# A change to a kernel

A Trainium2 kernel in raw Bass. Each change is traced through the code before it is run; then its result is given, and at the end why.

## The inputs

The reference program's inputs, by name, type and shape:

~~~text
L0_attn_x: float32 [4, 1024, 256]
L0_attn_w_q: float32 [256, 256]
L0_attn_w_k: float32 [256, 64]
L0_attn_w_v: float32 [256, 64]
L0_attn_w_o: float32 [256, 256]
L0_attn_attn_norm_w: float32 [256]
L0_attn_moe_norm_w: float32 [256]
L0_attn_gate_w: float32 [256, 8]
L0_attn_w1: float32 [8, 256, 128]
L0_attn_w3: float32 [8, 256, 128]
L0_attn_w2: float32 [8, 128, 256]
L0_ffn_gate_w: float32 [704, 256]
L0_ffn_up_w: float32 [704, 256]
L0_ffn_down_w: float32 [256, 704]
L0_ffn_gate_s: float32 [704]
L0_ffn_up_s: float32 [704]
L0_ffn_down_s: float32 [256]
~~~

## The kernel

This version passes the check below. Parts that the changes do not touch are left out, as marked.

~~~python
from contextlib import ExitStack
import numpy as np
import concourse.bass as bass
from concourse import mybir
P = 128
F32 = mybir.dt.float32
F32R = mybir.dt.float32r
BF16 = mybir.dt.bfloat16
ALU = mybir.AluOpType
ACT = mybir.ActivationFunctionType
AX_X = mybir.AxisListType.X
B, L, D = 4, 1024, 256
NH, NKV, HD = 16, 4, 16
NE, INTER = 8, 128
FI = 704
EPS = 1e-5
SCALE = HD ** -0.5
ROPE_BASE = 10000.0
TILES = L // P
CH = 512
CHUNKS = L // CH
CT = CH // P
KD = D // P
FM = -(-FI // P)
FIP = FM * P
GH = NH // NKV
QK = (NH + NKV) * HD
QKV = QK + NKV * HD
NEG = -1e30
TERMS = [(0, 0), (0, 1), (1, 0), (1, 1), (0, 2), (2, 0)]
SROWS = len(TERMS) * HD
MROWS = 3
QH = NH // 2
VW = 32
def smax_units(c):
    units = []
    for qt in range(c * CT, (c + 1) * CT):
        for k0 in range(0, (qt + 1) * P, CH):
            kn = min(CH, (qt + 1) * P - k0)
            n = min(GH, CH // kn)
            units += [(qt, list(range(j, j + n)), k0, kn) for j in range(0, GH, n)]
    return units
def attention_plan():
    plan = [("max", 0, 0, u) for u in range(len(smax_units(0)))]
    first = [("max", 0, 1, u) for u in range(len(smax_units(1)))]
# ... lines 46 to 65 left out
    plan.append(("value", NKV - 1, CHUNKS - 1, CHUNKS * CT - 1))
    plan.append(("turn", NKV - 1, CHUNKS - 1))
    return plan
class Count:
    def __init__(self, sem, per, base=0):
        self.sem, self.per, self.base = sem, per, base
    def at(self, b, k):
        return b * self.per + (k + self.base)
def build(nc, x, w_q, w_k, w_v, w_o, attn_w, moe_w, gate_w, w1, w3, w2,
          fg_w, fu_w, fd_w, fg_s, fu_s, fd_s, cos2, sin2, out):
    plan = attention_plan()
    units = [smax_units(c) for c in range(CHUNKS)]
    order = {}
    for step in plan:
        order[step] = sum(1 for s in order if s[0] == step[0])
    N_MAX, N_STEP = sum(1 for s in plan if s[0] == "max"), sum(1 for s in plan if s[0] == "score")
    N_HALF = NKV * CHUNKS
    spare = {s: n for n, s in enumerate(s for s in plan if s[0] in ("max", "mrow", "turn"))}
    N_SPARE = len(spare)
    ctx = ExitStack()
    with ctx:
        def sb(name, shape, dt):
            return ctx.enter_context(nc.sbuf_tensor(name, shape, dt))
        def sem(name):
            return ctx.enter_context(nc.semaphore(name))
        def count(name, per, base=0):
            return Count(sem(name), per, base)
        def pair(name, shape):
            return [sb(name + "_hi", shape, F32R), sb(name + "_lo", shape, F32R)]
# ... lines 95 to 100 left out
        fgate = pair("fgate", [P, KD, FIP])
        fup = pair("fup", [P, KD, FIP])
        fdown = pair("fdown", [P, FM, D])
        scale_g = sb("scale_g", [P, FM], F32)
        scale_u = sb("scale_u", [P, FM], F32)
# ... lines 106 to 122 left out
        xnT = pair("xnT", [P, KD, L])
        gsil = sb("gsil", [P, TILES, D], F32)
        vt = sb("vt", [P, TILES, NKV, VW], F32)
# ... lines 126 to 138 left out
        def shared(*stages):
            made, sizes = [], []
            for stage in stages:
                with ExitStack() as here:
                    got, size = [], 0
                    for name, shape, dt in stage:
                        got.append(here.enter_context(nc.sbuf_tensor(name, shape, dt)))
                        size += int(np.prod(shape[1:])) * (2 if dt == BF16 else 4)
                made.append(got)
                sizes.append(size)
            ctx.enter_context(nc.sbuf_tensor("hold_" + stages[0][0][0], [P, max(sizes)], mybir.dt.uint8))
            return made
        ((stage_w,), (qs, ks), (aoT_hi, aoT_lo, x1, hm, lgT, sgm, gu_hi, gu_lo)) = shared(
            [("stage_w", [P, 4, 2048], F32)],
            [("qs", [P, NH, L], BF16), ("ks", [P, NKV, L], BF16)],
            [("aoT_hi", [P, KD, CH], F32R), ("aoT_lo", [P, KD, CH], F32R), ("x1", [P, TILES, D], F32),
             ("hm", [P, CT, D], F32), ("lgT", [NE, CHUNKS, CH], F32), ("sgm", [P, 2, CH], F32),
             ("gu_hi", [P, 3, CH], F32R), ("gu_lo", [P, 3, CH], F32R)])
        ((pexp,), (xn, sgf, hd_hi, hd_lo)) = shared(
            [("pexp", [P, 4, 2, CH], F32)],
            [("xn", [P, CT, D], F32), ("sgf", [P, 2, CH], F32),
             ("hd_hi", [P, 2, CH], F32R), ("hd_lo", [P, 2, CH], F32R)])
# ... lines 161 to 167 left out
        aoT, gu, hd, hmT = [aoT_hi, aoT_lo], [gu_hi, gu_lo], [hd_hi, hd_lo], [hmT_hi, hmT_lo]
        ps_spare = ctx.enter_context(nc.psum_tensor("ps_spare", [P, 2, 512], F32))
        ps_main = ctx.enter_context(nc.psum_tensor("ps_main", [P, 4, 512], F32))
        ps_acc = ctx.enter_context(nc.psum_tensor("ps_acc", [P, 2, 512], F32))
# ... lines 172 to 186 left out
        xlo_done = count("xlo_done", CHUNKS)
# ... lines 188 to 194 left out
        fg_ps = count("fg_ps", CHUNKS * FM)
        fu_ps = count("fu_ps", CHUNKS * FM)
        fsil_done = count("fsil_done", CHUNKS * FM)
        fh_done = count("fh_done", CHUNKS * FM)
        fhi_done = count("fhi_done", CHUNKS * FM)
        flo_done = count("flo_done", CHUNKS * FM)
        fd_ps = count("fd_ps", CHUNKS * FM)
        gsil_done = count("gsil_done", CHUNKS)
# ... lines 203 to 205 left out
        ones_done = count("ones_done", 1)
        mrow_in = [count(f"mrow_in{c}", 16 * NKV) for c in range(CHUNKS)]
        st_ps = count("st_ps", 2 * N_STEP)
        exp_done = count("exp_done", 2 * N_STEP)
        N_DIAG = NKV * CHUNKS * CT
        tri_done = count("tri_done", 2 * N_DIAG)
        pv_done = count("pv_done", N_STEP)
        ot_done = count("ot_done", N_HALF)
# ... lines 214 to 232 left out
        N_EX = CHUNKS * NE
# ... lines 234 to 242 left out
        fin_done = count("fin_done", 2 * CHUNKS, 1)
# ... lines 244 to 246 left out
        DCHAIN, PCHAIN = DCHAIN_PER, PCHAIN_PER
# ... lines 248 to 260 left out
        LOADS = {"wqkv": 3, "fgate": 1, "fup": 1, "fdown": 3, "wo": 1, "wgate": 1,
                 "wg1": KD, "wu3": KD, "wd2": 1}
        SLOT_OF = {name: n % 4 for n, (name, *_) in enumerate(staged)}
        ds_b = ao[:, 0, :]
        def landed(name):
            n = [s[0] for s in staged].index(name)
            return 16 * sum(LOADS[staged[m][0]] for m in range(n % 4, n + 1, 4))
        def flat(t):
            return t[:, :, :].rearrange("p a b -> p (a b)") if len(t.shape) == 3 else \
                t[:, :, :, :].rearrange("p a b c -> p (a b c)")
        def turned(half, src):
            views = []
            for k in range(KD):
                i, o = src[:, k * QKV:(k + 1) * QKV], half[:, k, :]
                for a in range(2):
                    c = slice(a * P, (a + 1) * P)
                    views.append((o[:, c].rearrange("p (r h) -> p r h", r=HD), i[:, c].rearrange("p (h r) -> p r h", r=HD)))
                c = slice(NH * HD, QK)
                views.append((o[:, c].rearrange("p (r h) -> p r h", r=HD), i[:, c].rearrange("p (h r) -> p r h", r=HD)))
                views.append((o[:, QK:QKV], i[:, QK:QKV]))
            return views
        def blocks(t):
            return (t[:, 0:NH * HD].rearrange("p (a r h) -> p a r h", a=2, r=HD),
                    t[:, NH * HD:QK].rearrange("p (a r h) -> p a r h", a=1, r=HD))
        def wait_apart(eng, sem, value):
            value = eng.to_reg(value)
            eng.wait_ge(consts, 1)
            eng.wait_ge(sem, value)
# ... lines 289 to 340 left out
            def load_x(b, n, load):
                if n < 2 * TILES:
                    wait_apart(sp, x_used.sem, x_used.at(b, n + 1))
                if load >= 3 * TILES:
                    b, load = b + 1, load - 3 * TILES
                i = load % TILES
                sp.dma_start(xr[:, n % 4, :], x_v[bass.ds(b, 1), :, i, :].rearrange("a p d -> (a p) d")
                             if not isinstance(b, int) else x_v[b, :, i, :]).then_inc(x_in[n % 4].sem, 16)
# ... lines 349 to 386 left out
        def _(pool):
# ... lines 388 to 394 left out
            def link(ins):
                n[0] += 1
                ins.then_inc(pchain0, 1)
                pool.wait_ge(pchain0, n[0])
# ... lines 399 to 418 left out
            def body(b):
                k = [0]
                def link(ins):
                    k[0] += 1
                    ins.then_inc(pchain, 1)
                    wait_apart(pool, pchain, b * PCHAIN + k[0])
                for c in range(CHUNKS):
# ... lines 426 to 429 left out
                    link(nc.gpsimd.tensor_tensor(nmr[:, t], mv[:, t, 0], rstd[:, t], ALU.mult))
                    nc.gpsimd.tensor_scalar(nmr[:, t], nmr[:, t], -1.0, None, ALU.mult).then_inc(rstd_done.sem, 1)
                    link(nc.gpsimd.tensor_tensor(ptmp[:, 4:8], rstd[:, t], rstd[:, t], ALU.mult))
                    link(nc.gpsimd.tensor_tensor(ptmp[:, 4:8], ptmp[:, 4:8], mv[:, t, 1], ALU.mult))
                    link(nc.gpsimd.tensor_scalar(ptmp[:, 4:8], ptmp[:, 4:8], EPS, None, ALU.add))
                    nc.gpsimd.tensor_tensor(ratt[:, t], ptmp[:, 4:8], half_neg[:, 0:CT], ALU.pow)\
                        .then_inc(ratt_done.sem, 1)
                def rope(i):
                    pool.wait_ge(qkv_out.sem, qkv_out.at(b, i + 1))
                    if i >= 2:
                        pool.wait_ge(parts_done.sem, parts_done.at(b, i - 1))
                    cos = cos_t[:, i, :].rearrange("p (a r h) -> p a r h", a=1, h=1)
                    for o, s in zip(blocks(ra[:, i % 2, :]), blocks(qk[:, i % 2, :])):
                        last = nc.gpsimd.tensor_tensor(o, s, cos.to_broadcast(list(o.shape)), ALU.mult)
                    last.then_inc(ra_done.sem, 1)
                pool.wait_ge(w_lo_done, len(staged))
                pool.wait_ge(fin_done.sem, fin_done.at(b, 0))
                wait_apart(pool, out_sem.sem, out_sem.at(b, 0))
                wait_apart(pool, ratt_done.sem, ratt_done.at(b, CHUNKS))
                nc.gpsimd.memset(ks[SROWS:SROWS + MROWS, :, :], 1.0).then_inc(ones_done.sem, 1)
                wait_apart(pool, ones_done.sem, ones_done.at(b, 1))
                for j in range(CHUNKS * FM):
                    if j < TILES:
                        rope(j)
                    pool.wait_ge(fhi_done.sem, fhi_done.at(b, j + 1))
                    if j >= 2:
                        pool.wait_ge(fd_ps.sem, fd_ps.at(b, j - 1))
                    nc.gpsimd.tensor_tensor(hd_lo[:, j % 2, :], sgf[:, j % 2, :], hd_hi[:, j % 2, :].bitcast(F32),
                                            ALU.subtract).then_inc(flo_done.sem, 1)
                d = 0
                for s in plan:
                    if s[0] == "score" and s[3] >= s[2] * CT:
                        for pr in range(2):
                            n = 2 * order[s] + pr
                            wait_apart(pool, exp_done.sem, exp_done.at(b, n + 1))
                            v = pexp[:, n % 4, :, 0:P]
                            nc.gpsimd.affine_select(out=v, in_=v, compare_op=ALU.is_ge, fill=0.0, base=0,
                                                    pattern=[[0, 2], [1, P]], channel_multiplier=-1)\
                                .then_inc(tri_done.sem, 1)
                            d += 1
                for c in range(CHUNKS):
# ... lines 471 to 486 left out
        def _(act):
# ... lines 488 to 501 left out
            def body(b):
                for c in range(CHUNKS):
                    act.wait_ge(xt_ps.sem, xt_ps.at(b, c + 1))
                    nc.scalar.activation(xnT[0][:, :, c * CH:(c + 1) * CH], ps_main[:, 2 * c:2 * c + 2, :], ACT.Copy)\
                        .then_inc(xhi_done.sem, 1)
                def take_qkv(i):
                    act.wait_ge(qkv_ps.sem, qkv_ps.at(b, i + 1))
                    if i >= 2:
                        act.wait_ge(parts_done.sem, parts_done.at(b, i - 1))
                    if i % CT == 0:
                        act.wait_ge(ratt_done.sem, ratt_done.at(b, i // CT + 1))
                    nc.scalar.activation(qk[:, i % 2, :], ps_spare[:, 0, 0:QK], ACT.Copy, scale=ratt[:, i:i + 1])
                    nc.scalar.activation(vt[:, i, :, 0:HD],
                                         ps_spare[:, 0, QK:QKV].rearrange("p (h e) -> p h e", e=HD),
                                         ACT.Copy, scale=ratt[:, i:i + 1]).then_inc(qkv_out.sem, 1)
                def take_parts(i):
                    act.wait_ge(parts_ps.sem, parts_ps.at(b, i + 1))
                    t = slice(i * P, (i + 1) * P)
                    v = ps_spare[:, 1, :].bitcast(BF16).rearrange("p (a t) -> p a t", a=8)
                    nc.scalar.activation(qkT[:, 0:7, t], v[:, 0:7, :], ACT.Copy)
                    nc.scalar.activation(qkT[0:NKV * HD, 7, t], v[0:NKV * HD, 7, :], ACT.Copy)\
                        .then_inc(parts_out.sem, 1)
                def ffn_tail(c):
                    act.wait_ge(fd_ps.sem, fd_ps.at(b, (c + 1) * FM))
                    nc.scalar.activation(gsil[:, c * CT:(c + 1) * CT, :].rearrange("p t d -> p (t d)"),
                                         ps_acc[:, :, :].rearrange("p a n -> p (a n)"), ACT.Silu)\
                        .then_inc(gsil_done.sem, 1)
                take_qkv(0)
                for j in range(CHUNKS * FM):
                    c, m = divmod(j, FM)
                    if j + 1 < TILES:
                        take_qkv(j + 1)
                    act.wait_ge(fg_ps.sem, fg_ps.at(b, j + 1))
                    if j >= 2:
                        act.wait_ge(flo_done.sem, flo_done.at(b, j - 1))
                    nc.scalar.activation(sgf[:, j % 2, :], ps_main[:, j % 2, :], ACT.Silu, scale=scale_g[:, m:m + 1])\
                        .then_inc(fsil_done.sem, 1)
                    act.wait_ge(fh_done.sem, fh_done.at(b, j + 1))
                    if j >= 2:
                        act.wait_ge(fd_ps.sem, fd_ps.at(b, j - 1))
                    nc.scalar.activation(hd_hi[:, j % 2, :], sgf[:, j % 2, :], ACT.Copy).then_inc(fhi_done.sem, 1)
                    if 1 <= j <= TILES:
                        take_parts(j - 1)
                    if m == FM - 1:
                        ffn_tail(c)
                for s in plan:
                    if s[0] == "score":
                        _, g, c, kt = s
                        q0 = max(0, kt - c * CT) * P
                        w = CH - q0
                        for pr in range(2):
                            n = 2 * order[s] + pr
                            act.wait_ge(st_ps.sem, st_ps.at(b, n + 1))
                            if order[s] >= 2:
                                act.wait_ge(pv_done.sem, pv_done.at(b, order[s] - 1))
                            nc.scalar.activation(pexp[:, n % 4, :, 0:w], ps_main[:, 2 * pr:2 * pr + 2, 0:w], ACT.Exp,
                                                 scale=SCALE).then_inc(exp_done.sem, 1)
                    if s[0] == "value" and s[3] == (s[2] + 1) * CT - 1:
                        _, g, c, kt = s
                        h = g * CHUNKS + c
                        act.wait_ge(pv_done.sem, pv_done.at(b, order[s] + 1))
                        if h >= 2:
                            act.wait_ge(max_ps.sem, max_ps.at(b, spare[("turn", g - 1, c)] + 1))
                        nc.scalar.activation(ot[:, h % 2, :], ps_acc[:, h % 2, :], ACT.Copy).then_inc(ot_done.sem, 1)
                for c in range(CHUNKS):
                    act.wait_ge(aot_ps.sem, aot_ps.at(b, c + 1))
# ... lines 568 to 597 left out
        def _(dve):
# ... lines 599 to 625 left out
            def body(b):
                k = [0]
                def link(ins, wait=None):
                    k[0] += 1
                    ins.then_inc(dchain, 1)
                    if wait:
                        wait(dve, dchain, b * DCHAIN + k[0])
                    else:
                        dve.wait_ge(dchain, b * DCHAIN + k[0])
                def got_x(n):
                    dve.wait_ge(x_in[n % 4].sem, x_in[n % 4].at(b, 16 * (n // 4 + 1)))
                def stats(c):
                    for t in range(CT):
                        got_x(c * CT + t)
                        last = nc.vector.bn_stats(st6[:, t, :], xr[:, t, :])
                    link(last, wait_apart)
                    for t in range(CT):
                        last = nc.vector.bn_aggr(mv[:, c * CT + t, :], st6[:, t, :])
                    last.then_inc(st_done.sem, 1)
                def normalise(c):
                    dve.wait_ge(rstd_done.sem, rstd_done.at(b, c + 1))
                    if c:
                        dve.wait_ge(xt_ps.sem, xt_ps.at(b, c))
                    for t in range(CT):
                        i = c * CT + t
                        last = nc.vector.tensor_scalar(xn[:, t, :], xr[:, t, :], rstd[:, i:i + 1], nmr[:, i:i + 1],
                                                       ALU.mult, ALU.add)
                        last.then_inc(x_used.sem, 1)
                    return last
                def low(c):
                    dve.wait_ge(xhi_done.sem, xhi_done.at(b, c + 1))
                    t = slice(c * CH, (c + 1) * CH)
                    nc.vector.tensor_tensor(xnT[1][:, :, t], ps_main[:, 2 * c:2 * c + 2, :],
                                            xnT[0][:, :, t].bitcast(F32), ALU.subtract).then_inc(xlo_done.sem, 1)
                stats(0)
                normalise(0)
# ... lines 662 to 664 left out
                low(1)
                def rope(i):
                    s = i % 2
                    sn = sin_t[:, i, :].rearrange("p (a e two h) -> p a e two h", a=1, two=2, h=1)
                    if i:
                        dve.wait_ge(parts_done.sem, parts_done.at(b, i))
                    dve.wait_ge(qkv_out.sem, qkv_out.at(b, i + 1))
                    for dst, src in zip(blocks(rb[:, :]), blocks(qk[:, s, :])):
                        dst, src = (v.rearrange("p a (e two) h -> p a e two h", two=2) for v in (dst, src))
                        for o in range(2):
                            d = dst[:, :, :, o, :]
                            last = nc.vector.tensor_tensor(d, src[:, :, :, 1 - o, :],
                                                           sn[:, :, :, o, :].to_broadcast(list(d.shape)), ALU.mult)
                    link(last)
                    dve.wait_ge(ra_done.sem, ra_done.at(b, i + 1))
                    link(nc.vector.tensor_tensor(ra[:, s, :], ra[:, s, :], rb[:, :], ALU.add))
                    if i >= 2:
                        dve.wait_ge(parts_ps.sem, parts_ps.at(b, i - 1))
                    link(nc.vector.tensor_copy(parts[:, s, 0, :], ra[:, s, :]))
                    link(nc.vector.tensor_tensor(rb[:, :], ra[:, s, :], parts[:, s, 0, :], ALU.subtract))
                    link(nc.vector.tensor_copy(parts[:, s, 1, :], rb[:, :]))
                    nc.vector.tensor_tensor(parts[:, s, 2, :], rb[:, :], parts[:, s, 1, :], ALU.subtract)\
                        .then_inc(parts_done.sem, 1)
                for j in range(CHUNKS * FM):
                    if j < TILES:
                        rope(j)
                    m = j % FM
                    dve.wait_ge(fu_ps.sem, fu_ps.at(b, j + 1))
                    dve.wait_ge(fsil_done.sem, fsil_done.at(b, j + 1))
                    nc.vector.scalar_tensor_tensor(out=sgf[:, j % 2, :], in0=ps_main[:, 2 + j % 2, :],
                                                   scalar=scale_u[:, m:m + 1], in1=sgf[:, j % 2, :],
                                                   op0=ALU.mult, op1=ALU.mult).then_inc(fh_done.sem, 1)
                for s in plan:
                    if s[0] == "max":
                        _, g, c, u = s
                        qt, heads, k0, kn = units[c][u]
# ... lines 701 to 720 left out
                    elif s[0] == "mrow":
                        _, g, c = s
                        dve.wait_ge(max_ps.sem, max_ps.at(b, spare[s] + 1))
                        if g:
                            dve.wait_ge(mrow_in[c].sem, mrow_in[c].at(b, 16 * g))
                        nc.vector.tensor_copy(mrow[:, c, :],
                                              ps_spare[0:GH * MROWS, spare[s] % 2, :].bitcast(BF16)[:, 0:CH])\
# ... lines 728 to 738 left out
                                o, src[:, t, :, 0:HD],
                                rden[:, t, :].rearrange("p (j a) -> p j a", a=1).to_broadcast([P, GH, HD]), ALU.mult)
                        last.then_inc(max_used.sem, 1)
                for c in range(CHUNKS):
                    dve.wait_ge(aohi_done.sem, aohi_done.at(b, c + 1))
                    nc.vector.tensor_tensor(aoT[1][:, :, :], ps_main[:, 2 * c:2 * c + 2, :],
                                            aoT[0][:, :, :].bitcast(F32), ALU.subtract).then_inc(aolo_done.sem, 1)
                    for u in range(2):
# ... lines 747 to 755 left out
                        v = x1[:, i:i + 2, :].rearrange("p t d -> p (t d)")
                        nc.vector.tensor_tensor(v, v, ps_acc[:, u, :], ALU.add).then_inc(x1_done.sem, 1)
                        dve.wait_ge(x1_done.sem, x1_done.at(b, 2 * c + u + 1))
                        nc.vector.bn_stats(st6[:, 2 * u, :], x1[:, i, :])
# ... lines 760 to 777 left out
                def wide(v):
                    return v.rearrange("p (t a) -> p t a", a=1).to_broadcast([P, CT, NE])
# ... lines 780 to 842 left out
        def _(pe):
            def three(out_ap, a, bb, a_sel, b_sel, ks, first=True, last=True):
                todo = [(k, x, y) for k in ks for x, y in ((0, 0), (0, 1), (1, 0))]
                for n, (k, x, y) in enumerate(todo):
                    ins = nc.tensor.matmul(out_ap, a_sel(a[x], k), b_sel(bb[y], k), start=first and n == 0,
                                           stop=last and n == len(todo) - 1, skip_group_check=True)
                return ins
            pe.wait_ge(consts, 5)
            pe.wait_ge(w_lo_done, 4)
            def body(b):
                for c in range(CHUNKS):
# ... lines 854 to 860 left out
                    last.then_inc(xt_ps.sem, 1)
                def project(i):
                    if i % CT == 0:
                        pe.wait_ge(xlo_done.sem, xlo_done.at(b, i // CT + 1))
                    if i:
                        pe.wait_ge(qkv_out.sem, qkv_out.at(b, i))
                    three(ps_spare[:, 0, 0:QKV], xnT, wqkv, lambda t, k: t[:, k, i * P:(i + 1) * P],
                          lambda t, k: t[:, k, :], range(KD)).then_inc(qkv_ps.sem, 1)
                def turn_parts(i):
                    pe.wait_ge(parts_done.sem, parts_done.at(b, i + 1))
                    if i:
                        pe.wait_ge(parts_out.sem, parts_out.at(b, i))
                    o = ps_spare[:, 1, :].bitcast(BF16)
                    for p in range(3):
                        for h in range(2):
                            nc.tensor.transpose(o[:, (2 * p + h) * P:(2 * p + h + 1) * P],
                                                parts[:, i % 2, p, h * P:(h + 1) * P], identb[:, :])
                        row = p % 2 * NKV * HD
                        last = nc.tensor.transpose(o[row:row + NKV * HD, (6 + p // 2) * P:(7 + p // 2) * P],
                                                   parts[:, i % 2, p, NH * HD:QK], identb[:, :])
                    last.then_inc(parts_ps.sem, 1)
                def down(j):
                    c, m = divmod(j, FM)
                    pe.wait_ge(flo_done.sem, flo_done.at(b, j + 1))
                    if m == 0:
                        if c == 0:
                            pe.wait_ge(fin_done.sem, fin_done.at(b, 0))
                        else:
                            pe.wait_ge(gsil_done.sem, gsil_done.at(b, c))
                    for t in range(CT):
                        o = ps_acc[:, t // 2, t % 2 * D:(t % 2 + 1) * D]
                        ins = three(o, hd, fdown, lambda a, k: a[:, j % 2, t * P:(t + 1) * P],
                                    lambda a, k: a[:, m, :], [0], first=(m == 0 and t % 2 == 0), last=(m == FM - 1))
                    ins.then_inc(fd_ps.sem, 1)
                project(0)
                for j in range(CHUNKS * FM):
                    c, m = divmod(j, FM)
                    x_of = lambda t, k: t[:, k, c * CH:(c + 1) * CH]
                    w_of = lambda t, k: t[:, k, m * P:(m + 1) * P]
                    if j >= 2:
                        pe.wait_ge(fsil_done.sem, fsil_done.at(b, j - 1))
                    three(ps_main[:, j % 2, :], fgate, xnT, w_of, x_of, range(KD)).then_inc(fg_ps.sem, 1)
                    if j + 1 < TILES:
                        project(j + 1)
                    if j >= 2:
                        pe.wait_ge(fh_done.sem, fh_done.at(b, j - 1))
                    elif j == 0:
                        pe.wait_ge(xlo_done.sem, xlo_done.at(b, CHUNKS))
                    three(ps_main[:, 2 + j % 2, :], fup, xnT, w_of, x_of, range(KD)).then_inc(fu_ps.sem, 1)
                    if j:
                        down(j - 1)
                    if 1 <= j <= TILES:
                        turn_parts(j - 1)
                down(CHUNKS * FM - 1)
                loaded = set()
                def bank_free(s):
                    n = spare[s]
                    if n == 0:
                        pe.wait_ge(parts_out.sem, parts_out.at(b, TILES))
                    elif n >= 2:
                        pe.wait_ge(max_used.sem, max_used.at(b, n - 1))
                for s in plan:
                    if s[0] == "max":
                        _, g, c, u = s
                        if (g * GH // QH, c) not in loaded:
# ... lines 926 to 946 left out
                            ins = nc.tensor.transpose(o[:, t * P:(t + 1) * P],
                                                      mpart[:, c, t, :, :].rearrange("p n j -> p (n j)"), identb[:, :])
                        ins.then_inc(max_ps.sem, 1)
                    elif s[0] == "score":
                        _, g, c, kt = s
                        q0 = max(c * CH, kt * P)
                        w = (c + 1) * CH - q0
                        if order[s] == 0:
                            pe.wait_ge(ones_done.sem, ones_done.at(b, 1))
                        if kt == 0:
                            pe.wait_ge(mrow_in[c].sem, mrow_in[c].at(b, 16 * (g + 1)))
                        for pr in range(2):
                            n = 2 * order[s] + pr
                            if n >= 2:
                                pe.wait_ge(exp_done.sem, exp_done.at(b, n - 1))
                            elif n == 0:
                                pe.wait_ge(fh_done.sem, fh_done.at(b, CHUNKS * FM))
                            for j in range(2):
                                ins = nc.tensor.matmul(ps_main[:, 2 * pr + j, 0:w],
                                                       ks[0:SROWS + MROWS, g, kt * P:(kt + 1) * P],
                                                       qs[0:SROWS + MROWS, g * GH + 2 * pr + j, q0:q0 + w],
                                                       start=True, stop=True)
                            ins.then_inc(st_ps.sem, 1)
                    elif s[0] == "value":
                        _, g, c, kt = s
                        n = order[("score", g, c, kt)]
                        h = g * CHUNKS + c
                        q0 = max(0, kt - c * CT) * P
                        if kt >= c * CT:
                            pe.wait_ge(tri_done.sem, tri_done.at(b, 2 * (h * CT + kt - c * CT + 1)))
                        else:
                            pe.wait_ge(exp_done.sem, exp_done.at(b, 2 * n + 2))
                        if kt == 0:
                            if h >= 2:
                                pe.wait_ge(ot_done.sem, ot_done.at(b, h - 1))
                            elif h == 0:
                                pe.wait_ge(gsil_done.sem, gsil_done.at(b, CHUNKS))
                        for j in range(GH):
                            ins = nc.tensor.matmul(ps_acc[j * VW:(j + 1) * VW, h % 2, q0:CH], vt[:, kt, g, :],
                                                   pexp[:, (2 * n + j // 2) % 4, j % 2, 0:CH - q0],
                                                   start=(kt == 0), stop=(kt == (c + 1) * CT - 1),
                                                   skip_group_check=True)
                        ins.then_inc(pv_done.sem, 1)
                    elif s[0] == "turn":
                        _, g, c = s
                        h = g * CHUNKS + c
                        pe.wait_ge(ot_done.sem, ot_done.at(b, h + 1))
                        bank_free(s)
                        for t in range(CT):
                            ins = nc.tensor.transpose(ps_spare[:, spare[s] % 2, t * P:(t + 1) * P],
                                                      ot[:, h % 2, t * P:(t + 1) * P], ident[:, :])
                        ins.then_inc(max_ps.sem, 1)
                pe.wait_ge(max_used.sem, max_used.at(b, N_SPARE))
                pe.wait_ge(exp_done.sem, exp_done.at(b, 2 * N_STEP))
                pe.wait_ge(w_lo_done, len(staged))
                for c in range(CHUNKS):
                    for t in range(CT):
# ... lines 1004 to 1007 left out
                for c in range(CHUNKS):
                    pe.wait_ge(aolo_done.sem, aolo_done.at(b, c + 1))
                    for u in range(2):
                        if c == 0:
                            if u == 0:
                                pe.wait_ge(ot_done.sem, ot_done.at(b, N_HALF))
                        else:
                            pe.wait_ge(x1_done.sem, x1_done.at(b, 2 * (c - 1) + u + 1))
# ... lines 1016 to 1028 left out
                for c in range(CHUNKS):
                    pe.wait_ge(hmlo_done.sem, hmlo_done.at(b, c + 1))
                    three(ps_spare[:, c, :], wgate, hmT, lambda a, k: a[:, k, :],
                          lambda a, k: a[:, k, c * CH:(c + 1) * CH], range(KD)).then_inc(lg_ps.sem, 1)
                for c in range(CHUNKS):
                    wait_apart(pe, lg_out.sem, lg_out.at(b, c + 1))
# ... lines 1035 to 1038 left out
                def gate_up(n):
                    c, e = divmod(n, NE)
                    x_of = lambda a, k: a[:, k, c * CH:(c + 1) * CH]
                    w_of = lambda a, k: a[:, k, e, :]
                    if n >= 2:
                        pe.wait_ge(msil_done.sem, msil_done.at(b, n - 1))
                    three(ps_main[:, n % 2, :], wg1, hmT, w_of, x_of, range(KD)).then_inc(mg_ps.sem, 1)
                    if n >= 2:
                        pe.wait_ge(mu_used.sem, mu_used.at(b, n - 1))
                    three(ps_main[:, 2 + n % 2, :], wu3, hmT, w_of, x_of, range(KD)).then_inc(mu_ps.sem, 1)
                def weights(n):
                    c, e = divmod(n, NE)
                    if n == 0:
                        pe.wait_ge(ct_done.sem, ct_done.at(b, CHUNKS))
                    if n >= 2:
                        pe.wait_ge(mh_done.sem, mh_done.at(b, n - 1))
                    nc.tensor.matmul(ps_spare[:, n % 2, :], pick[:, e, :], cT[:, c, :], start=True, stop=True)\
                        .then_inc(wb_ps.sem, 1)
                def down2(n):
                    c, e = divmod(n, NE)
                    pe.wait_ge(mlo_done.sem, mlo_done.at(b, n + 1))
                    if e == 0 and c:
                        pe.wait_ge(fin_done.sem, fin_done.at(b, 2 * c))
                    if n == 0:
                        pe.wait_ge(x1_done.sem, x1_done.at(b, 2 * CHUNKS))
                    for t in range(CT):
                        ins = three(ps_acc[:, t // 2, t % 2 * D:(t % 2 + 1) * D], gu, wd2,
                                    lambda a, k: a[:, n % 3, t * P:(t + 1) * P], lambda a, k: a[:, e, :], [0],
                                    first=(e == 0 and t % 2 == 0), last=(e == NE - 1))
                    ins.then_inc(md_ps.sem, 1)
# ... lines 1069 to 1086 left out
DCHAIN_PER = 126
PCHAIN_PER = 18
_INS = ['L0_attn_x', 'L0_attn_w_q', 'L0_attn_w_k', 'L0_attn_w_v', 'L0_attn_w_o', 'L0_attn_attn_norm_w',
        'L0_attn_moe_norm_w', 'L0_attn_gate_w', 'L0_attn_w1', 'L0_attn_w3', 'L0_attn_w2', 'L0_ffn_gate_w',
        'L0_ffn_up_w', 'L0_ffn_down_w', 'L0_ffn_gate_s', 'L0_ffn_up_s', 'L0_ffn_down_s']
_TURNED = ('L0_ffn_gate_w', 'L0_ffn_up_w', 'L0_ffn_down_w')
def rope_tables():
    half = HD // 2
    inv = (np.float32(1.0) / np.float32(ROPE_BASE) ** (np.arange(half, dtype=np.float32) / np.float32(half)))
    ang = np.arange(L, dtype=np.float32)[:, None] * inv.astype(np.float32)[None, :]
    c, s = np.cos(ang).astype(np.float32), np.sin(ang).astype(np.float32)
    return np.repeat(c, 2, axis=1), np.stack([-s, s], axis=-1).reshape(L, HD)
def kernel(**inputs):
# ... lines 1100 to 1105 left out
    for name in _INS:
# ... lines 1107 to 1109 left out
        args.append(nc.dram_tensor(f"in_{name}_dram", a.shape, _mybir.dt.from_np(a.dtype), kind="ExternalInput").ap())
    for name, a in zip(("cos", "sin"), rope_tables()):
        arrays[f"in_{name}_dram"] = a
        args.append(nc.dram_tensor(f"in_{name}_dram", a.shape, _mybir.dt.from_np(a.dtype), kind="ExternalInput").ap())
    out = nc.dram_tensor("out_0_dram", (B, L, D), _mybir.dt.float32, kind="ExternalOutput").ap()
# ... lines 1115 to 1118 left out
~~~

## The check

Each version is built for the chip and then run in the instruction-level simulator with its race detector on. The run must end, and the outputs must be finite and agree with the reference within bounds. A version can fail by a data race, a semaphore race, a deadlock, NaN or inf, wrong values, a read of memory that it has not written, or a refusal by the build. The simulator fills memory that was never written with NaN and refuses most reads of bytes that still belong to an earlier tile.

## Change 1, to the kernel above

~~~diff
--- before.py
+++ after.py
@@ -66,6 +66,24 @@
     plan.append(("value", NKV - 1, CHUNKS - 1, CHUNKS * CT - 1))
     plan.append(("turn", NKV - 1, CHUNKS - 1))
     return plan
+EARLY_FROM, EARLY = 6, 6
+def early_steps(plan, j):
+    lead = [s for s in plan if s[0] != "score"][:next(n for n, s in enumerate(plan) if s[0] == "score")]
+    part = lead[EARLY * (j - EARLY_FROM):EARLY * (j - EARLY_FROM + 1)] if j >= EARLY_FROM else []
+    return part[:2], part[2:]
+def micro_steps(steps):
+    main, side, out = [], [], []
+    for s in steps:
+        if s[0] in ("score", "value"):
+            main += [s + (0,), s + (1,)]
+        else:
+            side.append(s)
+    for n, s in enumerate(main):
+        out += [s] + side[len(side) * n // len(main):len(side) * (n + 1) // len(main)]
+    return out if main else side
+def segments(plan):
+    cuts = [n for n, s in enumerate(plan) if s[0] == "score"] + [len(plan)]
+    return [plan[:cuts[0]]] + [plan[a:b] for a, b in zip(cuts, cuts[1:])]
 class Count:
     def __init__(self, sem, per, base=0):
         self.sem, self.per, self.base = sem, per, base
@@ -82,6 +100,8 @@
     N_HALF = NKV * CHUNKS
     spare = {s: n for n, s in enumerate(s for s in plan if s[0] in ("max", "mrow", "turn"))}
     N_SPARE = len(spare)
+    early = [early_steps(plan, j) for j in range(CHUNKS * FM)]
+    late = plan[sum(len(a) + len(b) for a, b in early):]
     ctx = ExitStack()
     with ctx:
         def sb(name, shape, dt):
@@ -449,8 +469,9 @@
                 nc.gpsimd.memset(ks[SROWS:SROWS + MROWS, :, :], 1.0).then_inc(ones_done.sem, 1)
                 wait_apart(pool, ones_done.sem, ones_done.at(b, 1))
                 for j in range(CHUNKS * FM):
-                    if j < TILES:
-                        rope(j)
+                    for i in (2 * j, 2 * j + 1):
+                        if i < TILES:
+                            rope(i)
                     pool.wait_ge(fhi_done.sem, fhi_done.at(b, j + 1))
                     if j >= 2:
                         pool.wait_ge(fd_ps.sem, fd_ps.at(b, j - 1))
@@ -527,10 +548,15 @@
                                          ps_acc[:, :, :].rearrange("p a n -> p (a n)"), ACT.Silu)\
                         .then_inc(gsil_done.sem, 1)
                 take_qkv(0)
+                take_qkv(1)
                 for j in range(CHUNKS * FM):
                     c, m = divmod(j, FM)
-                    if j + 1 < TILES:
-                        take_qkv(j + 1)
+                    for i in (2 * j + 2, 2 * j + 3):
+                        if i < TILES:
+                            take_qkv(i)
+                    if 1 <= j <= TILES // 2:
+                        take_parts(2 * j - 2)
+                        take_parts(2 * j - 1)
                     act.wait_ge(fg_ps.sem, fg_ps.at(b, j + 1))
                     if j >= 2:
                         act.wait_ge(flo_done.sem, flo_done.at(b, j - 1))
@@ -540,8 +566,6 @@
                     if j >= 2:
                         act.wait_ge(fd_ps.sem, fd_ps.at(b, j - 1))
                     nc.scalar.activation(hd_hi[:, j % 2, :], sgf[:, j % 2, :], ACT.Copy).then_inc(fhi_done.sem, 1)
-                    if 1 <= j <= TILES:
-                        take_parts(j - 1)
                     if m == FM - 1:
                         ffn_tail(c)
                 for s in plan:
@@ -685,16 +709,7 @@
                     link(nc.vector.tensor_copy(parts[:, s, 1, :], rb[:, :]))
                     nc.vector.tensor_tensor(parts[:, s, 2, :], rb[:, :], parts[:, s, 1, :], ALU.subtract)\
                         .then_inc(parts_done.sem, 1)
-                for j in range(CHUNKS * FM):
-                    if j < TILES:
-                        rope(j)
-                    m = j % FM
-                    dve.wait_ge(fu_ps.sem, fu_ps.at(b, j + 1))
-                    dve.wait_ge(fsil_done.sem, fsil_done.at(b, j + 1))
-                    nc.vector.scalar_tensor_tensor(out=sgf[:, j % 2, :], in0=ps_main[:, 2 + j % 2, :],
-                                                   scalar=scale_u[:, m:m + 1], in1=sgf[:, j % 2, :],
-                                                   op0=ALU.mult, op1=ALU.mult).then_inc(fh_done.sem, 1)
-                for s in plan:
+                def spare_step(s):
                     if s[0] == "max":
                         _, g, c, u = s
                         qt, heads, k0, kn = units[c][u]
@@ -739,6 +754,22 @@
                                 o, src[:, t, :, 0:HD],
                                 rden[:, t, :].rearrange("p (j a) -> p j a", a=1).to_broadcast([P, GH, HD]), ALU.mult)
                         last.then_inc(max_used.sem, 1)
+                for j in range(CHUNKS * FM):
+                    for i in (2 * j, 2 * j + 1):
+                        if i < TILES:
+                            rope(i)
+                    for s in early[j][0]:
+                        spare_step(s)
+                    m = j % FM
+                    dve.wait_ge(fu_ps.sem, fu_ps.at(b, j + 1))
+                    dve.wait_ge(fsil_done.sem, fsil_done.at(b, j + 1))
+                    nc.vector.scalar_tensor_tensor(out=sgf[:, j % 2, :], in0=ps_main[:, 2 + j % 2, :],
+                                                   scalar=scale_u[:, m:m + 1], in1=sgf[:, j % 2, :],
+                                                   op0=ALU.mult, op1=ALU.mult).then_inc(fh_done.sem, 1)
+                    for s in early[j][1]:
+                        spare_step(s)
+                for s in late:
+                    spare_step(s)
                 for c in range(CHUNKS):
                     dve.wait_ge(aohi_done.sem, aohi_done.at(b, c + 1))
                     nc.vector.tensor_tensor(aoT[1][:, :, :], ps_main[:, 2 * c:2 * c + 2, :],
@@ -879,39 +910,6 @@
                         last = nc.tensor.transpose(o[row:row + NKV * HD, (6 + p // 2) * P:(7 + p // 2) * P],
                                                    parts[:, i % 2, p, NH * HD:QK], identb[:, :])
                     last.then_inc(parts_ps.sem, 1)
-                def down(j):
-                    c, m = divmod(j, FM)
-                    pe.wait_ge(flo_done.sem, flo_done.at(b, j + 1))
-                    if m == 0:
-                        if c == 0:
-                            pe.wait_ge(fin_done.sem, fin_done.at(b, 0))
-                        else:
-                            pe.wait_ge(gsil_done.sem, gsil_done.at(b, c))
-                    for t in range(CT):
-                        o = ps_acc[:, t // 2, t % 2 * D:(t % 2 + 1) * D]
-                        ins = three(o, hd, fdown, lambda a, k: a[:, j % 2, t * P:(t + 1) * P],
-                                    lambda a, k: a[:, m, :], [0], first=(m == 0 and t % 2 == 0), last=(m == FM - 1))
-                    ins.then_inc(fd_ps.sem, 1)
-                project(0)
-                for j in range(CHUNKS * FM):
-                    c, m = divmod(j, FM)
-                    x_of = lambda t, k: t[:, k, c * CH:(c + 1) * CH]
-                    w_of = lambda t, k: t[:, k, m * P:(m + 1) * P]
-                    if j >= 2:
-                        pe.wait_ge(fsil_done.sem, fsil_done.at(b, j - 1))
-                    three(ps_main[:, j % 2, :], fgate, xnT, w_of, x_of, range(KD)).then_inc(fg_ps.sem, 1)
-                    if j + 1 < TILES:
-                        project(j + 1)
-                    if j >= 2:
-                        pe.wait_ge(fh_done.sem, fh_done.at(b, j - 1))
-                    elif j == 0:
-                        pe.wait_ge(xlo_done.sem, xlo_done.at(b, CHUNKS))
-                    three(ps_main[:, 2 + j % 2, :], fup, xnT, w_of, x_of, range(KD)).then_inc(fu_ps.sem, 1)
-                    if j:
-                        down(j - 1)
-                    if 1 <= j <= TILES:
-                        turn_parts(j - 1)
-                down(CHUNKS * FM - 1)
                 loaded = set()
                 def bank_free(s):
                     n = spare[s]
@@ -919,7 +917,7 @@
                         pe.wait_ge(parts_out.sem, parts_out.at(b, TILES))
                     elif n >= 2:
                         pe.wait_ge(max_used.sem, max_used.at(b, n - 1))
-                for s in plan:
+                def spare_step(s):
                     if s[0] == "max":
                         _, g, c, u = s
                         if (g * GH // QH, c) not in loaded:
@@ -947,46 +945,6 @@
                             ins = nc.tensor.transpose(o[:, t * P:(t + 1) * P],
                                                       mpart[:, c, t, :, :].rearrange("p n j -> p (n j)"), identb[:, :])
                         ins.then_inc(max_ps.sem, 1)
-                    elif s[0] == "score":
-                        _, g, c, kt = s
-                        q0 = max(c * CH, kt * P)
-                        w = (c + 1) * CH - q0
-                        if order[s] == 0:
-                            pe.wait_ge(ones_done.sem, ones_done.at(b, 1))
-                        if kt == 0:
-                            pe.wait_ge(mrow_in[c].sem, mrow_in[c].at(b, 16 * (g + 1)))
-                        for pr in range(2):
-                            n = 2 * order[s] + pr
-                            if n >= 2:
-                                pe.wait_ge(exp_done.sem, exp_done.at(b, n - 1))
-                            elif n == 0:
-                                pe.wait_ge(fh_done.sem, fh_done.at(b, CHUNKS * FM))
-                            for j in range(2):
-                                ins = nc.tensor.matmul(ps_main[:, 2 * pr + j, 0:w],
-                                                       ks[0:SROWS + MROWS, g, kt * P:(kt + 1) * P],
-                                                       qs[0:SROWS + MROWS, g * GH + 2 * pr + j, q0:q0 + w],
-                                                       start=True, stop=True)
-                            ins.then_inc(st_ps.sem, 1)
-                    elif s[0] == "value":
-                        _, g, c, kt = s
-                        n = order[("score", g, c, kt)]
-                        h = g * CHUNKS + c
-                        q0 = max(0, kt - c * CT) * P
-                        if kt >= c * CT:
-                            pe.wait_ge(tri_done.sem, tri_done.at(b, 2 * (h * CT + kt - c * CT + 1)))
-                        else:
-                            pe.wait_ge(exp_done.sem, exp_done.at(b, 2 * n + 2))
-                        if kt == 0:
-                            if h >= 2:
-                                pe.wait_ge(ot_done.sem, ot_done.at(b, h - 1))
-                            elif h == 0:
-                                pe.wait_ge(gsil_done.sem, gsil_done.at(b, CHUNKS))
-                        for j in range(GH):
-                            ins = nc.tensor.matmul(ps_acc[j * VW:(j + 1) * VW, h % 2, q0:CH], vt[:, kt, g, :],
-                                                   pexp[:, (2 * n + j // 2) % 4, j % 2, 0:CH - q0],
-                                                   start=(kt == 0), stop=(kt == (c + 1) * CT - 1),
-                                                   skip_group_check=True)
-                        ins.then_inc(pv_done.sem, 1)
                     elif s[0] == "turn":
                         _, g, c = s
                         h = g * CHUNKS + c
@@ -996,6 +954,91 @@
                             ins = nc.tensor.transpose(ps_spare[:, spare[s] % 2, t * P:(t + 1) * P],
                                                       ot[:, h % 2, t * P:(t + 1) * P], ident[:, :])
                         ins.then_inc(max_ps.sem, 1)
+                def down(j, between):
+                    c, m = divmod(j, FM)
+                    pe.wait_ge(flo_done.sem, flo_done.at(b, j + 1))
+                    if m == 0:
+                        if c == 0:
+                            pe.wait_ge(fin_done.sem, fin_done.at(b, 0))
+                        else:
+                            pe.wait_ge(gsil_done.sem, gsil_done.at(b, c))
+                    for t in range(CT):
+                        for s in between[t:t + 1] if t < CT - 1 else between[t:]:
+                            spare_step(s)
+                        o = ps_acc[:, t // 2, t % 2 * D:(t % 2 + 1) * D]
+                        ins = three(o, hd, fdown, lambda a, k: a[:, j % 2, t * P:(t + 1) * P],
+                                    lambda a, k: a[:, m, :], [0], first=(m == 0 and t % 2 == 0), last=(m == FM - 1))
+                    ins.then_inc(fd_ps.sem, 1)
+                project(0)
+                project(1)
+                for j in range(CHUNKS * FM):
+                    c, m = divmod(j, FM)
+                    x_of = lambda t, k: t[:, k, c * CH:(c + 1) * CH]
+                    w_of = lambda t, k: t[:, k, m * P:(m + 1) * P]
+                    if j >= 2:
+                        pe.wait_ge(fsil_done.sem, fsil_done.at(b, j - 1))
+                    three(ps_main[:, j % 2, :], fgate, xnT, w_of, x_of, range(KD)).then_inc(fg_ps.sem, 1)
+                    if 2 * j + 2 < TILES:
+                        project(2 * j + 2)
+                    for s in early[j][0]:
+                        spare_step(s)
+                    if 1 <= j <= TILES // 2:
+                        turn_parts(2 * j - 2)
+                    if j >= 2:
+                        pe.wait_ge(fh_done.sem, fh_done.at(b, j - 1))
+                    elif j == 0:
+                        pe.wait_ge(xlo_done.sem, xlo_done.at(b, CHUNKS))
+                    three(ps_main[:, 2 + j % 2, :], fup, xnT, w_of, x_of, range(KD)).then_inc(fu_ps.sem, 1)
+                    if 2 * j + 3 < TILES:
+                        project(2 * j + 3)
+                    if j:
+                        down(j - 1, early[j][1])
+                    if 1 <= j <= TILES // 2:
+                        turn_parts(2 * j - 1)
+                down(CHUNKS * FM - 1, [])
+                for s in [m for seg in segments(late) for m in micro_steps(seg)]:
+                    if s[0] == "score":
+                        _, g, c, kt, pr = s
+                        q0 = max(c * CH, kt * P)
+                        w = (c + 1) * CH - q0
+                        n = 2 * order[s[:4]] + pr
+                        if n == 0:
+                            pe.wait_ge(ones_done.sem, ones_done.at(b, 1))
+                        if kt == 0 and pr == 0:
+                            pe.wait_ge(mrow_in[c].sem, mrow_in[c].at(b, 16 * (g + 1)))
+                        if n >= 2:
+                            pe.wait_ge(exp_done.sem, exp_done.at(b, n - 1))
+                        elif n == 0:
+                            pe.wait_ge(fh_done.sem, fh_done.at(b, CHUNKS * FM))
+                        for j in range(2):
+                            ins = nc.tensor.matmul(ps_main[:, 2 * pr + j, 0:w],
+                                                   ks[0:SROWS + MROWS, g, kt * P:(kt + 1) * P],
+                                                   qs[0:SROWS + MROWS, g * GH + 2 * pr + j, q0:q0 + w],
+                                                   start=True, stop=True)
+                        ins.then_inc(st_ps.sem, 1)
+                    elif s[0] == "value":
+                        _, g, c, kt, pr = s
+                        n = order[("score", g, c, kt)]
+                        h = g * CHUNKS + c
+                        q0 = max(0, kt - c * CT) * P
+                        if kt >= c * CT:
+                            pe.wait_ge(tri_done.sem, tri_done.at(b, 2 * (h * CT + kt - c * CT) + pr + 1))
+                        else:
+                            pe.wait_ge(exp_done.sem, exp_done.at(b, 2 * n + pr + 1))
+                        if kt == 0 and pr == 0:
+                            if h >= 2:
+                                pe.wait_ge(ot_done.sem, ot_done.at(b, h - 1))
+                            elif h == 0:
+                                pe.wait_ge(gsil_done.sem, gsil_done.at(b, CHUNKS))
+                        for j in (2 * pr, 2 * pr + 1):
+                            ins = nc.tensor.matmul(ps_acc[j * VW:(j + 1) * VW, h % 2, q0:CH], vt[:, kt, g, :],
+                                                   pexp[:, (2 * n + j // 2) % 4, j % 2, 0:CH - q0],
+                                                   start=(kt == 0), stop=(kt == (c + 1) * CT - 1),
+                                                   skip_group_check=True)
+                        if pr:
+                            ins.then_inc(pv_done.sem, 1)
+                    else:
+                        spare_step(s)
                 pe.wait_ge(max_used.sem, max_used.at(b, N_SPARE))
                 pe.wait_ge(exp_done.sem, exp_done.at(b, 2 * N_STEP))
                 pe.wait_ge(w_lo_done, len(staged))
~~~

### Trace

1. The diff, hunk by hunk.
- New helpers `early_steps`, `micro_steps`, `segments`, with `EARLY_FROM, EARLY = 6, 6`; `build` gains `early` and `late`.
- Pool: two `rope` calls per trip (`ra`, `qkv_out`, `parts_done`, `ra_done`).
- ACT: `take_qkv(1)` before the loop, then two `take_qkv` and two `take_parts` per trip ahead of the `sgf` activation; the old `take_parts(j - 1)` is removed (`qk`, `vt`, `qkT`, `ps_spare` banks 0 and 1).
- DVE: `spare_step` becomes a function; two `rope` calls per trip; early steps before and after the `fh_done` product.
- PE: `down` takes `between`; `project` and `turn_parts` run twice per trip; early spare steps sit inside the loop; score and value steps split by `pr` (`ps_spare`, `ps_acc`, `ps_main`, `st_ps`, `tri_done`, `pv_done`).

2. Sizes. TILES = 1024/128 = 8, CHUNKS = 2, CT = 4, FM = 6, so j runs 0 to 11. `project` indices are 0, 1 before the loop, then 2, 3 at j=0, 4, 5 at j=1 and 6, 7 at j=2. `turn_parts` indices are 0, 1 at j=1 up to 6, 7 at j=4. ACT's `take_qkv` and `take_parts` cover the same sets. Each index occurs once, so the totals agree.

3. `early` and `late`. `lead` takes the plan's entries up to the first score, and since nothing before that is a score, `lead` is a plan prefix. j=6 takes `lead[0:6]`, j=7 takes `lead[6:12]`, and so on. `late` is the plan from the length consumed. The prefix starts with the `smax_units(0)` entries: qt=0 gives 1 unit, qt=1 gives 2, qt=2 and qt=3 give 4 each, 11 in all. So the first six entries are max steps with spare numbers 0 to 5. The rest of `attention_plan` is left out. PE and DVE walk the prefix in the same order, so numbering holds.

4. Trip j=0. PE: `project(1)` waits `qkv_out.at(b, 1)`, met by `take_qkv(0)`. `project(2)` waits for 2, met by `take_qkv(1)`, which ACT runs before the loop with no `parts_done` wait (i < 2). `project(3)` waits for 3, from ACT's `take_qkv(2)`, which waits `parts_done.at(b, 1)`, i.e. rope(0). DVE's rope(0) needs `qkv_out` 1 and `ra_done` 1; both arrive. `take_qkv(3)` waits `parts_done` 2, rope(1), which has no `parts_ps` wait. ACT's `sgf` and `hd_hi` of j=0 follow, with `fh_done` from DVE after rope(1). Trip 0 completes.

5. Trip j=1, the first with doubled `turn_parts`. Does a cycle form between PE, ACT and DVE? ACT's order is:
`for i in (2 * j + 2, 2 * j + 3):` giving `take_qkv(4)`, `take_qkv(5)`, and only then `take_parts(0)`, `take_parts(1)`.
`take_qkv(4)` executes `act.wait_ge(parts_done.sem, parts_done.at(b, i - 1))` with value 3, so ropes 0, 1, 2. Rope(2) on DVE waits `parts_ps.at(b, i - 1)` = 1, which is `turn_parts(0)`. PE issues that at j=1 after `project(4)`, which needs `qkv_out` 4, already given by `take_qkv(3)`. `turn_parts(0)` has no `parts_out` wait (i = 0). So `take_qkv(4)` passes.

6. `take_qkv(5)`. Its wait is `parts_done.at(b, 4)`: ropes 0 to 3 of this batch. Rope(3) on DVE reaches
`if i >= 2: dve.wait_ge(parts_ps.sem, parts_ps.at(b, i - 1))` with value 2, so it needs `turn_parts(0)` and `turn_parts(1)`. The increment of `parts_done` comes only on rope's last subtraction, after that wait.
`turn_parts(1)` on PE executes
`if i: pe.wait_ge(parts_out.sem, parts_out.at(b, i))` with value 1, so it needs `take_parts(0)`.
`take_parts(0)` on ACT stands after `take_qkv(5)` in the same trip, and its increment `.then_inc(parts_out.sem, 1)` is the only printed one.
The ring is: ACT `take_qkv(5)` waits on DVE rope(3), which waits on PE `turn_parts(1)`, which waits on ACT `take_parts(0)`, which is behind `take_qkv(5)`. Each engine has its own instruction stream and synchronises only through semaphores, as the Trainium skill's architecture page puts it, so a blocked ACT wait is not overtaken by later ACT work.

7. Could an offset in the left-out `count(...)` lines break the ring? `Count.at` adds `b * per + base`, and a base only matches increments made before the loop. The passing code uses the same counts with relative indices: at i=2 `take_qkv` guards `qk[:, i % 2]` with `at(b, 1)`, the end of rope(0), and `bank_free` uses `parts_out.at(b, TILES)` for all eight. In the old order the corresponding wait was `take_qkv(5)` at j=4, after `take_parts(2)` at j=3. Rope(3) then needed only `turn_parts(1)`, whose `take_parts(0)` ran at j=1, so it had slack. The new order moves `take_qkv(5)` ahead of the very first `take_parts`. The ring stands regardless of timing.

8. A second place: early steps inside `down(5, early[6][1])`. ACT at j=5 ends with `ffn_tail(0)`, waiting `fd_ps.at(b, 6)`, raised after `down(5)`. PE runs that at j=6 with `between` = spare 2, 3, 4, 5: number 2 at t=0, 3 at t=1, 4 at t=2. Number 4 in `bank_free` waits `max_used.at(b, 3)`, so DVE must finish number 2. DVE does number 2 in `early[6][1]`, after `dve.wait_ge(fsil_done.sem, fsil_done.at(b, j + 1))` with value 7. ACT raises that at j=6, after `ffn_tail(0)`. This is another ring, provided the left-out max branch calls `bank_free`; its `n == 0` branch points that way, spare 0 being a max step.

9. Remaining places. On PE at j=6, spare 0 waits `parts_out.at(b, TILES)`, covering both `ps_spare` banks after `turn_parts(7)` and `project(7)`, so no bank is shared. The value split uses `tri_done` 2·(...)+pr+1, matching Pool's increment per `pr`; `pexp` slot (2n + pr) % 4 is the one named. `pv_done` is raised only with `pr` = 1, one per step as before. `st_ps` still gets one per `pr`. The operands are those of the earlier code. No race precedes trip 1: `qk` and `ra` reuse keep their `parts_done` waits.

10. Weighing. The ring of step 6 is met first, in batch 0 at j=1, and rests only on printed lines; step 8 lies later and partly on an unseen call. Neither depends on schedule. The forecast is that the run stops with ACT waiting in `take_qkv(5)`, DVE in rope(3) and PE in `turn_parts(1)`: a deadlock.

Verdict before the run: it deadlocks (chance of passing: 3 in 100).

### Result

The version deadlocked.

~~~text
DeadlockException: Deadlock detected!
simulate(): machine quiescent with 43 timeline(s) still parked — deadlock:
  core 0 I-1296: parked on SemWait { wait: SyncWait { sync_type: semaphore, id: 125, ant_name: Some("parts_done"), wait_mode: sem_ge_reg, wait_value: None, wait_reg: Some("Activation_tmp_1271") }, receive_overhead_ns: 8 }
  core 0 I-187: parked on SemWait { wait: SyncWait { sync_type: semaphore, id: 127, ant_name: Some("parts_out"), wait_mode: sem_ge_reg, wait_value: None, wait_reg: Some("SP_tmp_183") }, receive_overhead_ns: 0 }
  core 0 I-2415: parked on SemWait { wait: SyncWait { sync_type: semaphore, id: 126, ant_name: Some("parts_ps"), wait_mode: sem_ge_reg, wait_value: None, wait_reg: Some("DVE_tmp_2333") }, receive_overhead_ns: 7 }
  core 0 I-4080: parked on SemWait { wait: SyncWait { sync_type: semaphore, id: 127, ant_name: Some("parts_out"), wait_mode: sem_ge_reg, wait_value: None, wait_reg: Some("PE_tmp_3973") }, receive_overhead_ns: 29 }
[cut]
~~~

## Trying a fix

Step 6 found it: I-1296 waits on `parts_done` in `take_qkv(5)`, I-2415 on `parts_ps` in rope(3), I-4080 on `parts_out` in `turn_parts(1)`; the message is cut. Repairs must put `take_parts(0)` before `take_qkv(5)`, and `ffn_tail(0)` after `sgf` of trip 6, against step 8's likely ring.

~~~diff
--- before.py
+++ after.py
@@ -555,7 +555,6 @@
                         if i < TILES:
                             take_qkv(i)
-                    if 1 <= j <= TILES // 2:
-                        take_parts(2 * j - 2)
-                        take_parts(2 * j - 1)
+                        if 1 <= j <= TILES // 2:
+                            take_parts(i - 4)
                     act.wait_ge(fg_ps.sem, fg_ps.at(b, j + 1))
                     if j >= 2:
@@ -563,10 +562,11 @@
                     nc.scalar.activation(sgf[:, j % 2, :], ps_main[:, j % 2, :], ACT.Silu, scale=scale_g[:, m:m + 1])\
                         .then_inc(fsil_done.sem, 1)
+                    if m == 0 and c:
+                        ffn_tail(c - 1)
                     act.wait_ge(fh_done.sem, fh_done.at(b, j + 1))
                     if j >= 2:
                         act.wait_ge(fd_ps.sem, fd_ps.at(b, j - 1))
                     nc.scalar.activation(hd_hi[:, j % 2, :], sgf[:, j % 2, :], ACT.Copy).then_inc(fhi_done.sem, 1)
-                    if m == FM - 1:
-                        ffn_tail(c)
+                ffn_tail(CHUNKS - 1)
                 for s in plan:
                     if s[0] == "score":
~~~

Each `take_qkv` is now followed by the `take_parts` that frees bank 1 for the next `turn_parts`, and `fsil_done` 7 is raised before ACT waits for `down(5)`. `down(6)` still waits for `gsil_done` 1, and all totals stay the same. The remaining risk is the left-out part of the plan: `micro_steps` could put a turn before its value when a segment holds several side steps, and left-out waits may conflict with early steps. Chance of passing: 80 in 100.

The patched version passed the check.

The pass bears out the ring of step 6, which the first hunk breaks with the doubled trips kept (the patched version was not run on a chip). "Each `take_qkv` is now followed" by a `take_parts` holds only from the first trip with turned parts on: `take_qkv(0)` to `take_qkv(3)` have none behind them, and `take_parts(4)` to `take_parts(7)` run with no `take_qkv` left. What breaks the ring is `take_parts(0)` between `take_qkv(4)` and `take_qkv(5)`. The second hunk, which moves `ffn_tail(0)` behind the `sgf` activation of j=6, was not tested alone. The need for it rests on a `bank_free` call in left-out lines, so it is not proven. "Repairs must put" overstates it: DVE could instead run "for s in early[j][1]:" before its `fsil_done` wait.

## Why change 1 failed

A ring of waits in which each increment stands behind another wait of the ring stalls in every schedule. The rule comes from the code's waits, with the Trainium skill's statement that engines have separate instruction streams synchronised by semaphores. Before the change one projection per trip put `take_qkv(5)` at j=4, after `take_parts(0)` at j=1. On a chip, an unsatisfiable set of waits would hang too (not run).

The trace in hindsight. Step 6 decided it. Recounted: values 4, 2 and 1 in step 6; 11 units in step 3; `take_qkv(5)` at j=4 in the old order in step 7. Step 8's second ring rests on the left-out max branch calling `bank_free`; the failing run stopped before it. The patched version does not have it, since `ffn_tail(c - 1)` now follows the `fsil_done` increment at j=6, so its pass does not show whether the ring was real. Step 7's doubt about count bases is settled by the deadlock. Step 9's split of score and value steps was reached by the patched version, which passed with it unchanged; the turn order feared when the patch was proposed did not stop it.

To carry over. When work in a software-pipelined loop is moved, or a trip is made to do more items, walk each engine's new program order against every wait that the work meets, and check that no engine's wait needs, directly or through other engines, an increment that it issues later itself.
